# A change to a kernel

A Trainium2 kernel in Tile for eight cores. Each change is traced through the code before it is run; then its result is given, and at the end why.

## The inputs

From the reference program:

~~~python
kernel_name = 'mk_prb_d2_jaxref_r4_662963'
~~~

The reference program's inputs, by name, type and shape, before any split over the cores:

~~~text
L0_attn_x: bfloat16 [8, 512, 256]
L0_attn_w_down_q: bfloat16 [128, 256]
L0_attn_w_down_kv: bfloat16 [128, 256]
L0_attn_w_up_q: bfloat16 [1024, 128]
L0_attn_w_up_k: bfloat16 [1024, 128]
L0_attn_w_up_v: bfloat16 [1024, 128]
L0_attn_w_out: bfloat16 [256, 1024]
L0_attn_ln_scale: bfloat16 [256]
L0_attn_ln_bias: bfloat16 [256]
L0_ffn_w1: bfloat16 [1024, 256]
L0_ffn_b1: bfloat16 [1024]
L0_ffn_w2: bfloat16 [256, 1024]
L0_ffn_b2: bfloat16 [256]
L1_attn_Wq: bfloat16 [256, 256]
L1_attn_Wk: bfloat16 [256, 256]
L1_attn_Wv: bfloat16 [256, 256]
L1_attn_Wo: bfloat16 [256, 256]
L1_ffn_Wg: bfloat16 [256, 8]
L1_ffn_bg: bfloat16 [8]
L1_ffn_W1: bfloat16 [8, 256, 1024]
L1_ffn_b1: bfloat16 [8, 1024]
L1_ffn_W2: bfloat16 [8, 1024, 256]
L1_ffn_b2: bfloat16 [8, 256]
~~~

## The kernel

This version passes the check below.

~~~python
import numpy as np
import concourse.bass as bass
from concourse import mybir
F32 = mybir.dt.float32
F32R = mybir.dt.float32r
BF = mybir.dt.bfloat16
FH = mybir.dt.float16
A = mybir.AluOpType
AF = mybir.ActivationFunctionType
AX = mybir.AxisListType.X
S, D, H, DH, NP = 512, 256, 16, 64, 8
EPS = 1e-5
def input_shard_spec():
    return {"L0_attn_x": (("core_a", "core_b", "hbm"), None, None)}
def _rope_tables():
    inv = 1.0 / 10000.0 ** (np.arange(0, 64, 2, dtype=np.float32) / 64)
    fr = np.outer(np.arange(S, dtype=np.float32), inv)
    cos = np.concatenate([np.cos(fr), np.cos(fr)], -1)[:, ::2].T
    sin = np.concatenate([np.sin(fr), np.sin(fr)], -1)[:, ::2].T
    ct = np.concatenate([cos] * 4, 0)
    st = np.concatenate([-sin, sin, -sin, sin], 0)
    return ct.astype(np.float32), st.astype(np.float32)
def kernel(tc, ins, outs):
    nc = tc.nc
    ACT, DVE, POOL, PE = nc.scalar, nc.vector, nc.gpsimd, nc.tensor
    ct_np, st_np = _rope_tables()
    rope_d = nc.inline_tensor(np.stack([ct_np, st_np], 1))
    ident_d = nc.inline_tensor(np.eye(128, dtype=np.float32))
    bdm = np.zeros((128, 4, 17), np.float32)
    for h in range(4):
        bdm[32 * h : 32 * h + 32, h] = 1
    tri = (np.arange(128)[:, None] <= np.arange(128)[None, :]).astype(np.float32)
    mask_d = nc.inline_tensor(np.concatenate([bdm.reshape(128, 68), tri], 1))
    pi = np.arange(128)
    ohm = np.zeros((128, 512), np.float32)
    ohm[:, 0:128] = pi[:, None] % 16 == pi[None, :] % 16
    ohm[:, 128:256] = pi[:, None] < pi[None, :]
    ohm[:, 256:320] = (pi[:, None] // 16 == (np.arange(64) % 8)[None, :])
    ohm[:, 320:328] = np.arange(8)[None, :]
    ohm[:, 328:336] = pi[:, None] + 128 * np.arange(8)[None, :]
    ohm[:, 336:344] = 1
    route_d = nc.inline_tensor(ohm)
    iota_d = nc.inline_tensor(np.broadcast_to(np.arange(512, dtype=np.float16), (128, 512)).copy())
    from contextlib import ExitStack
    with ExitStack() as es:
        cp = es.enter_context(tc.sbuf_pool(name="const", bufs=1))
        l0_es = es.enter_context(ExitStack())
        lp = l0_es.enter_context(tc.sbuf_pool(name="l0", bufs=1))
        early_es = l0_es.enter_context(ExitStack())
        ep = early_es.enter_context(tc.sbuf_pool(name="early", bufs=1))
        ps2 = es.enter_context(tc.psum_pool(name="ps2", bufs=2))
        ps1 = es.enter_context(tc.psum_pool(name="ps1", bufs=2))
        psS = es.enter_context(tc.psum_pool(name="psS", bufs=2))
        def P2(name="p2"):
            return ps2.tile([128, 2, 512], F32, name="p2")
        def P1(shape=None, dt=F32):
            return ps1.tile(shape or [128, 512], dt, name="p1")
        alt = [0]
        def PA(shape=None, dt=F32):
            alt[0] ^= 1
            return P1(shape, dt) if alt[0] else PS(shape, dt)
        def PS(shape=None, dt=F32):
            return psS.tile(shape or [128, 512], dt, name="s")
        def sb(shape, dt, name):
            return cp.tile(shape, dt, name=name)
        def l0(shape, dt, name, **kw):
            return lp.tile(shape, dt, name=name, **kw)
        def el(shape, dt, name):
            return ep.tile(shape, dt, name=name)
        flip = [0]
        def evac(out, in_, eng=None):
            if eng is None:
                flip[0] ^= 1
                eng = "v" if flip[0] else "s"
            if eng == "v":
                DVE.tensor_copy(out, in_)
            else:
                ACT.copy(out, in_)
        xb = el([128, 4, D], BF, "xb")
        nc.sync.dma_start(out=xb[:], in_=ins["L0_attn_x"][0].rearrange("(t p) d -> p t d", p=128))
        identf = sb([128, 128], F32, "identf")
        nc.scalar.dma_start(out=identf[:], in_=ident_d[:, :])
        wdn = el([128, 2, D], BF, "wdn")
        nc.scalar.dma_start(out=wdn[:, 0, :], in_=ins["L0_attn_w_down_q"][:, :])
        nc.scalar.dma_start(out=wdn[:, 1, :], in_=ins["L0_attn_w_down_kv"][:, :])
        vec = el([128, 128], BF, "vec")
        nc.scalar.dma_start(out=vec[0:64, :], in_=ins["L1_ffn_b1"][:, :].rearrange("e (f p) -> (e f) p", p=128))
        nc.scalar.dma_start(out=vec[64:72, :], in_=ins["L0_ffn_b1"][:].rearrange("(f p) -> f p", p=128))
        nc.scalar.dma_start(out=vec[72:74, :], in_=ins["L0_attn_ln_scale"][:].rearrange("(f p) -> f p", p=128))
        nc.scalar.dma_start(out=vec[74:76, :], in_=ins["L0_attn_ln_bias"][:].rearrange("(f p) -> f p", p=128))
        wup = []
        for nm in ("q", "k", "v"):
            t = el([128, 8, 128], BF, "wup" + nm)
            nc.sync.dma_start(out=t[:], in_=ins["L0_attn_w_up_" + nm][:, :].rearrange("(a p) c -> p a c", p=128))
            wup.append(t)
        rope = l0([128, 2, S], F32, "rope")
        nc.sync.dma_start(out=rope[:], in_=rope_d[:, :, :])
        w1 = el([128, 8, D], BF, "w1")
        nc.sync.dma_start(out=w1[:], in_=ins["L0_ffn_w1"][:, :].rearrange("(a p) d -> p a d", p=128))
        w2 = el([128, 2, 1024], BF, "w2")
        nc.sync.dma_start(out=w2[:], in_=ins["L0_ffn_w2"][:, :].rearrange("(a p) d -> p a d", p=128))
        wout = el([128, 2, 1024], BF, "wout")
        nc.sync.dma_start(out=wout[:], in_=ins["L0_attn_w_out"][:, :].rearrange("(a p) d -> p a d", p=128))
        b2row = sb([1, D], BF, "b2row")
        nc.sync.dma_start(out=b2row[:], in_=ins["L0_ffn_b2"][:].rearrange("(o d) -> o d", o=1))
        wl1 = el([128, 4, 2, D], BF, "wl1")
        for i, nm in enumerate(("Wq", "Wk", "Wv", "Wo")):
            nc.sync.dma_start(out=wl1[:, i], in_=ins["L1_attn_" + nm][:, :].rearrange("(a p) d -> p a d", p=128))
        wg = sb([128, 2, 8], BF, "wg")
        nc.sync.dma_start(out=wg[:], in_=ins["L1_ffn_Wg"][:, :].rearrange("(a p) e -> p a e", p=128))
        bgr = sb([1, 8], BF, "bgr")
        nc.sync.dma_start(out=bgr[:], in_=ins["L1_ffn_bg"][:].rearrange("(o d) -> o d", o=1))
        b2e = sb([8, D], BF, "b2e")
        nc.sync.dma_start(out=b2e[:], in_=ins["L1_ffn_b2"][:, :])
        masks = sb([128, 196], F32, "masks")
        nc.sync.dma_start(out=masks[:], in_=mask_d[:, :])
        route = sb([128, 512], F32, "route")
        nc.sync.dma_start(out=route[:], in_=route_d[:, :])
        iota = sb([128, 512], FH, "iota")
        nc.sync.dma_start(out=iota[:], in_=iota_d[:, :])
        W1 = sb([128, 8, 2, 1024], BF, "W1")
        W2 = sb([128, 8, 8, D], BF, "W2")
        for e in range(8):
            nc.sync.dma_start(out=W1[:, e], in_=ins["L1_ffn_W1"][e].rearrange("(a p) f -> p a f", p=128))
            nc.sync.dma_start(out=W2[:, e], in_=ins["L1_ffn_W2"][e].rearrange("(a p) d -> p a d", p=128))
        identb = sb([128, 128], BF, "identb")
        ACT.copy(identb[:], identf[:])
        identh = sb([128, 128], FH, "identh")
        POOL.tensor_copy(identh[:], identf[:])
        onesb = sb([1, 128], BF, "onesb")
        POOL.memset(onesb[:], 1.0)
        vaug = l0([128, 4, H, 65], BF, "vaug")
        POOL.memset(vaug[:, :, :, 64:65], 1.0)
        trib = sb([128, 128], BF, "trib")
        POOL.tensor_copy(trib[:], route[:, 128:256])
        trib2 = sb([128, 128], BF, "trib2")
        POOL.tensor_copy(trib2[:], masks[:, 68:196])
        onesq = sb([128, 128], BF, "onesq")
        POOL.memset(onesq[:], 1.0)
        mhalf = sb([128, 4], F32, "mhalf")
        POOL.memset(mhalf[:], -0.5)
        st6 = sb([128, 4, 6], F32, "st6")
        mv = sb([128, 4, 2], F32, "mv")
        for t in range(4):
            DVE.bn_stats(st6[:, t], xb[:, t])
            DVE.bn_aggr(mv[:, t], st6[:, t])
        ve = sb([128, 4], F32, "ve")
        r1 = sb([128, 4], F32, "r1")
        r2 = sb([128, 4], F32, "r2")
        DVE.tensor_scalar(ve[:], mv[:, :, 1], EPS, None, op0=A.add)
        POOL.tensor_tensor(r1[:], ve[:], mhalf[:], op=A.pow)
        DVE.tensor_tensor(r2[:], r1[:], r1[:], op=A.mult)
        DVE.tensor_tensor(r2[:], r2[:], mv[:, :, 1], op=A.mult)
        DVE.tensor_scalar(r2[:], r2[:], EPS, None, op0=A.add)
        POOL.tensor_tensor(r2[:], r2[:], mhalf[:], op=A.pow)
        xn = el([128, 4, D], F32, "xn")
        xnh = el([128, 4, D], FH, "xnh")
        xh = el([128, 4, D], F32, "xh")
        xr = sb([128, 4, D], F32, "xr")
        for t in range(4):
            DVE.tensor_scalar(xn[:, t], xb[:, t], mv[:, t, 0:1], r1[:, t : t + 1], op0=A.subtract, op1=A.mult)
            DVE.tensor_scalar(xh[:, t], xn[:, t], r2[:, t : t + 1], None, op0=A.mult)
        vecp = PA([128, 128], BF)
        PE.transpose(vecp[:, 0:76], vec[0:76, :], identb[0:76, 0:76])
        vecT = sb([128, 76], F32, "vecT")
        ACT.copy(vecT[:], vecp[:, 0:76])
        hT = el([128, 2, S], F32, "hT")
        for k in range(2):
            p = PA()
            for t in range(4):
                PE.transpose(p[:, t * 128 : t * 128 + 128], xh[:, t, k * 128 : k * 128 + 128], identf[:])
            ACT.activation(hT[:, k], p[:], AF.Identity, scale=vecT[:, 72 + k : 73 + k], bias=vecT[:, 74 + k : 75 + k])
        wdT = el([128, 2, 2, 128], F32, "wdT")
        p = PA([128, 512], BF)
        for i in range(2):
            for k in range(2):
                PE.transpose(p[:, (2 * i + k) * 128 : (2 * i + k) * 128 + 128], wdn[:, i, k * 128 : k * 128 + 128], identb[:])
        DVE.tensor_copy(wdT[:], p[:].rearrange("p (a b c) -> p a b c", a=2, b=2))
        cT = []
        for i in range(2):
            p = PA()
            for k in range(2):
                PE.matmul(p[:], lhsT=wdT[:, i, k], rhs=hT[:, k], start=k == 0, stop=k == 1)
            c = l0([128, S], F32R, f"cT{i}")
            ACT.copy(c[:], p[:])
            cT.append(c)
        wuT = []
        for i in range(2):
            t = l0([128, 2, H, 2, 32], F32R, f"wuT{i}")
            for half in range(2):
                p = PA([128, 512], BF)
                for a in range(4):
                    PE.transpose(p[:, a * 128 : a * 128 + 128], wup[i][:, half * 4 + a, :], identb[:])
                pv = p[:].rearrange("p (h j two) -> p h two j", h=8, two=2)
                DVE.tensor_copy(t[:, 0, half * 8 : half * 8 + 8], pv)
                ACT.copy(t[:, 1, half * 8 : half * 8 + 8, 0], pv[:, :, 1])
                ACT.copy(t[:, 1, half * 8 : half * 8 + 8, 1], pv[:, :, 0])
            wuT.append(t)
        wvT = el([128, 1024], F32R, "wvT")
        for half in range(2):
            p = PA([128, 512], BF)
            for a in range(4):
                PE.transpose(p[:, a * 128 : a * 128 + 128], wup[2][:, half * 4 + a, :], identb[:])
            ACT.copy(wvT[:, half * 512 : half * 512 + 512], p[:])
        for t in range(4):
            p = P2()
            for half in range(2):
                PE.matmul(p[:, half], lhsT=cT[1][:, t * 128 : t * 128 + 128], rhs=wvT[:, half * 512 : half * 512 + 512], start=True, stop=True)
            ACT.copy(vaug[:, t, :, 0:64], p[:].rearrange("p a (h d) -> p (a h) d", d=64))
        xnT = el([128, 2, S], FH, "xnT")
        for t in range(4):
            POOL.tensor_copy(xnh[:, t], xn[:, t])
            POOL.tensor_tensor(xr[:, t], xn[:, t], xb[:, t], op=A.add)
        for k in range(2):
            p = PA([128, 512], FH)
            for t in range(4):
                PE.transpose(p[:, t * 128 : t * 128 + 128], xnh[:, t, k * 128 : k * 128 + 128], identh[:])
            ACT.copy(xnT[:, k], p[:])
        qk = [[None] * NP, [None] * NP]
        def make_qk(pr, i):
            src = []
            ts = []
            for v in range(2):
                p = P1()
                PE.matmul(p[:], lhsT=wuT[i][:, v, 2 * pr : 2 * pr + 2], rhs=cT[i][:], start=True, stop=True)
                t = l0([128, S], F32, "t%d%d" % (i, v), bufs=2 - i)
                if i == 0:
                    DVE.tensor_tensor(t[:], p[:], rope[:, v], op=A.mult)
                else:
                    ACT.copy(t[:], p[:])
                    POOL.tensor_tensor(t[:], t[:], rope[:, v], op=A.mult)
                ts.append(t)
            r = l0([128, S], F32R, "qk%d" % i, bufs=3)
            POOL.tensor_tensor(r[:], ts[0][:], ts[1][:], op=A.add)
            qk[i][pr] = r
        make_qk(0, 1)
        make_qk(0, 0)
        a1 = sb([128, 8], F32, "a1")
        DVE.tensor_reduce(a1[:], w1[:], axis=AX, op=A.add, apply_absolute_value=True)
        DVE.tensor_scalar(a1[:], a1[:], 1.0 / 256, None, op0=A.mult)
        s1 = w1
        ACT.sign(w1[:], w1[:])
        s2 = el([128, 2, 1024], FH, "s2")
        ACT.sign(s2[:], w2[:])
        a2 = sb([128, 2], F32, "a2")
        DVE.tensor_reduce(a2[:], w2[:], axis=AX, op=A.add, apply_absolute_value=True)
        DVE.tensor_scalar(a2[:], a2[:], 1.0 / 1024, None, op0=A.mult)
        for k in range(2):
            DVE.tensor_scalar(s2[:, k], s2[:, k], a2[:, k : k + 1], None, op0=A.mult)
        s1T = el([128, 2, 1024], FH, "s1T")
        for k in range(2):
            for half in range(2):
                p = PA([128, 512], BF)
                for a in range(4):
                    PE.transpose(p[:, a * 128 : a * 128 + 128], s1[:, half * 4 + a, k * 128 : k * 128 + 128], identb[:])
                evac(s1T[:, k, half * 512 : half * 512 + 512], p[:])
        s2T = el([128, 8, D], FH, "xh")
        woT = l0([128, 8, D], FH, "woT")
        for f in range(0, 8, 2):
            p = PA([128, 512], FH)
            for j in range(2):
                for k in range(2):
                    PE.transpose(p[:, (2 * j + k) * 128 : (2 * j + k) * 128 + 128], s2[:, k, (f + j) * 128 : (f + j) * 128 + 128], identh[:])
            evac(s2T[:, f : f + 2], p[:].rearrange("p (a b) -> p a b", a=2))
            p = PA([128, 512], BF)
            for j in range(2):
                for k in range(2):
                    PE.transpose(p[:, (2 * j + k) * 128 : (2 * j + k) * 128 + 128], wout[:, k, (f + j) * 128 : (f + j) * 128 + 128], identb[:])
            evac(woT[:, f : f + 2], p[:].rearrange("p (a b) -> p a b", a=2))
        gT = el([128, 8, S], FH, "gT")
        for f in range(8):
            p = PA()
            for k in range(2):
                PE.matmul(p[:], lhsT=s1T[:, k, f * 128 : f * 128 + 128], rhs=xnT[:, k], start=k == 0, stop=k == 1)
            ACT.activation(gT[:, f], p[:], AF.Gelu, scale=a1[:, f : f + 1], bias=vecT[:, 64 + f : 65 + f])
        for t in range(4):
            p = PA([128, D])
            for f in range(8):
                PE.matmul(p[:], lhsT=gT[:, f, t * 128 : t * 128 + 128], rhs=s2T[:, f], start=f == 0, stop=False)
            PE.matmul(p[:], lhsT=onesb[:], rhs=b2row[:], start=False, stop=True)
            DVE.tensor_tensor(xr[:, t], p[:], xr[:, t], op=A.add)
        wl1T = sb([128, 2, 1024], BF, "wl1T")
        for k in range(2):
            for half in range(2):
                p = PA([128, 512], BF)
                for j in range(2):
                    for a in range(2):
                        PE.transpose(p[:, (2 * j + a) * 128 : (2 * j + a) * 128 + 128], wl1[:, 2 * half + j, a, k * 128 : k * 128 + 128], identb[:])
                evac(wl1T[:, k, half * 512 : half * 512 + 512], p[:])
        early_es.close()
        wp = l0_es.enter_context(tc.sbuf_pool(name="late", bufs=1, reuse_waits="tile"))
        M = l0([128, NP, 4, 2], BF, "M")
        o_sb = wp.tile([128, 4, 1024], FH, name="o_sb")
        PTs = {}
        def do_s(pr, u):
            qt, hh = divmod(u, 2)
            q, k = qk[0][pr], qk[1][pr]
            p = PS()
            PE.matmul(p[:], lhsT=q[64 * hh : 64 * hh + 64, qt * 128 : qt * 128 + 128], rhs=k[64 * hh : 64 * hh + 64, :], start=True, stop=True)
            DVE.tensor_reduce(M[:, pr, qt, hh : hh + 1], p[:], axis=AX, op=A.max, negate=True)
        def do_t(pr, kt):
            q, k = qk[0][pr], qk[1][pr]
            p = P2()
            for hh in range(2):
                PE.matmul(p[:, hh], lhsT=k[64 * hh : 64 * hh + 64, kt * 128 : kt * 128 + 128], rhs=q[64 * hh : 64 * hh + 64, :], start=True, stop=False)
            for hh in range(2):
                for qt in range(4):
                    PE.matmul(p[:, hh, qt * 128 : qt * 128 + 128], lhsT=M[:, pr, qt, hh : hh + 1].to_broadcast([128, 128]), rhs=identb[:], start=False, stop=qt == 3)
            e = wp.tile([128, 2, S], BF, name="PT", bufs=8)
            ACT.activation(e[:], p[:], AF.Exp, scale=0.125)
            PTs[pr, kt] = e
        def do_pv(pr, hh):
            h = 2 * pr + hh
            p = P1([128, 4, 65])
            for qt in range(4):
                for kt in range(4):
                    PE.matmul(p[:, qt], lhsT=PTs[pr, kt][:, hh, qt * 128 : qt * 128 + 128], rhs=vaug[:, kt, h], start=kt == 0, stop=kt == 3)
            rc = wp.tile([128, 4], F32, name="rc", bufs=4)
            DVE.reciprocal(rc[:], p[:, :, 64])
            if hh == 0:
                DVE.tensor_tensor(o_sb[:, :, h * 64 : h * 64 + 64], p[:, :, 0:64], rc[:].unsqueeze(2).to_broadcast([128, 4, 64]), op=A.mult)
            else:
                for qt in range(4):
                    ACT.activation(o_sb[:, qt, h * 64 : h * 64 + 64], p[:, qt, 0:64], AF.Copy, scale=rc[:, qt : qt + 1])
        make_qk(1, 1)
        make_qk(1, 0)
        for u in range(8):
            do_s(0, u)
        for pr in range(NP + 1):
            for u in range(4):
                if pr < NP:
                    do_t(pr, u)
                if pr + 1 < NP:
                    do_s(pr + 1, 2 * u)
                    do_s(pr + 1, 2 * u + 1)
                if u < 2 and pr + 2 < NP:
                    make_qk(pr + 2, 1 - u)
                if u >= 2 and pr >= 1:
                    do_pv(pr - 1, u - 2)
        oT = wp.tile([128, 8, S], FH, name="oT")
        for f in range(8):
            p = PA([128, 512], FH)
            for t in range(4):
                PE.transpose(p[:, t * 128 : t * 128 + 128], o_sb[:, t, f * 128 : f * 128 + 128], identh[:])
            evac(oT[:, f], p[:])
        x1 = sb([128, 4, D], F32, "x1")
        mv2 = sb([128, 4, 2], F32, "mv2")
        for t in range(4):
            p = PA([128, D])
            for f in range(8):
                PE.matmul(p[:], lhsT=oT[:, f, t * 128 : t * 128 + 128], rhs=woT[:, f], start=f == 0, stop=f == 7)
            DVE.tensor_tensor(x1[:, t], p[:], xr[:, t], op=A.add)
        l0_es.close()
        wp = es.enter_context(tc.sbuf_pool(name="l1", bufs=1, reuse_waits="tile"))
        lv = wp.tile([128, 4, H, 17], BF, name="lv")
        POOL.memset(lv[:, :, :, 16:17], 1.0)
        lqk = wp.tile([128, 4, 2, H, 32], BF, name="lqk")
        POOL.memset(lqk[:], 0.0)
        ytmp = [wp.tile([128, 2, 512], FH, name="ytmp%d" % i) for i in range(2)]
        for i in range(2):
            POOL.memset(ytmp[i][:], 0.0)
        rr = wp.tile([128, 4], F32, name="rr")
        y = wp.tile([128, 4, D], F32, name="y")
        yb = wp.tile([128, 4, D], FH, name="yb")
        yTh = wp.tile([128, 2, S], FH, name="yTh")
        yTl = wp.tile([128, 2, S], FH, name="yTl")
        mx8 = wp.tile([128, 4, 8], F32, name="mx8")
        ix = wp.tile([128, 4, 8], mybir.dt.uint16, name="ix")
        for t in range(4):
            DVE.bn_stats(st6[:, t], x1[:, t])
            DVE.bn_aggr(mv2[:, t], st6[:, t])
            DVE.tensor_scalar(ve[:, t : t + 1], mv2[:, t, 1:2], EPS, None, op0=A.add)
            POOL.tensor_tensor(rr[:, t : t + 1], ve[:, t : t + 1], mhalf[:, t : t + 1], op=A.pow)
            DVE.tensor_scalar(y[:, t], x1[:, t], mv2[:, t, 0:1], rr[:, t : t + 1], op0=A.subtract, op1=A.mult)
            ACT.copy(yb[:, t], y[:, t])
            p = PA([128, 2, 128])
            ts = slice(t * 128, t * 128 + 128)
            for k in range(2):
                PE.transpose(p[:, k], y[:, t, k * 128 : k * 128 + 128], identf[:])
            ACT.copy(yTh[:, :, ts], p[:])
            DVE.tensor_tensor(yTl[:, :, ts], p[:], yTh[:, :, ts], op=A.subtract)
            p = PA([128, 8])
            for k in range(2):
                PE.matmul(p[:], lhsT=yTh[:, k, ts], rhs=wg[:, k], start=k == 0, stop=False)
                PE.matmul(p[:], lhsT=yTl[:, k, ts], rhs=wg[:, k], start=False, stop=False)
            PE.matmul(p[:], lhsT=onesb[:], rhs=bgr[:], start=False, stop=True)
            DVE.max(mx8[:, t], p[:])
            DVE.max_index(ix[:, t], mx8[:, t], p[:])
        sel = wp.tile([128, 4, 8], F32, name="sel")
        ixf = wp.tile([128, 4, 2], F32, name="ixf")
        eq = wp.tile([128, 2, 4, 8], F32, name="eq")
        DVE.tensor_copy(ixf[:], ix[:, :, 0:2])
        e8 = route[:, 320:328].unsqueeze(1).to_broadcast([128, 4, 8])
        for w in range(2):
            DVE.tensor_tensor(eq[:, w], e8, ixf[:, :, w : w + 1].to_broadcast([128, 4, 8]), op=A.is_equal)
        selb = wp.tile([128, 4, 8], BF, name="selb")
        DVE.tensor_tensor(selb[:], eq[:, 0], eq[:, 1], op=A.add)
        p = PA([128, 5, 8])
        for t in (4, 0, 1, 2, 3):
            last = 3 if t == 4 else t
            for j in range(last + 1):
                PE.matmul(p[:, t], lhsT=(trib if j == t else onesq)[:], rhs=selb[:, j], start=j == 0, stop=j == last)
        cnt = wp.tile([1, 8], mybir.dt.int32, name="cnt")
        DVE.tensor_scalar(cnt[:], p[0:1, 4], 1.0, None, op0=A.max)
        posm = wp.tile([128, 4, 8], F32, name="posm")
        DVE.tensor_tensor(sel[:], eq[:, 0], eq[:, 1], op=A.add)
        DVE.scalar_tensor_tensor(posm[:], p[:, 0:4], 1.0, sel[:], op0=A.add, op1=A.mult)
        DVE.tensor_scalar(posm[:], posm[:], -1.0, None, op0=A.add)
        shp = {}
        for eng, key in ((DVE, "dve"), (PE, "pe"), (ACT, "act")):
            nr = [eng.alloc_register("%s_n%d" % (key, e)) for e in range(8)]
            one = eng.alloc_register("%s_one" % key)
            eng.reg_mov(one, 1)
            eng.load(nr, cnt[0:1, 0:8])
            for h in range(2):
                es4 = range(4 * h, 4 * h + 4)
                eng.move_shape([eng.shape_register(e) for e in es4], [[(one, nr[e]), (one, one), (one, one), (one, one)] for e in es4])
            for e in range(8):
                shp[key, e] = [eng.shape_register(e), eng.shape_register(8 + e)]
            if key == "act":
                two, big = eng.alloc_register("act_two"), eng.alloc_register("act_big")
                eng.reg_mov(two, 2)
                eng.reg_mov(big, 512)
                for h in range(2):
                    es4 = range(4 * h, 4 * h + 4)
                    eng.move_shape([eng.shape_register(8 + e) for e in es4], [[(one, nr[e]), (big, two), (one, one), (one, one)] for e in es4])
        nf = wp.tile([128, 8], F32, name="nf")
        off = wp.tile([128, 9], F32, name="off")
        offi = wp.tile([1, 8], mybir.dt.int32, name="offi")
        gsl = wp.tile([128, 4, 8], F32, name="gsl")
        slots = wp.tile([128, 2, 4], F32, name="slots")
        slotb = wp.tile([128, 2, 4], FH, name="slotb")
        sbc = wp.tile([128, 2, S], FH, name="sbc")
        ssel = wp.tile([128, 8, S], FH, name="ssel")
        offr = []
        def slot_setup():
            DVE.tensor_copy(nf[:], pcnt[:, 4])
            DVE.memset(off[:, 0:1], 0.0)
            DVE.tensor_tensor_scan(off[:, 1:9], route[:, 336:344], nf[:], 0.0, op0=A.mult, op1=A.add)
            DVE.tensor_copy(offi[:], off[0:1, 0:8])
            DVE.tensor_tensor(gsl[:], pcnt[:, 0:4], off[:, 0:8].unsqueeze(1).to_broadcast([128, 4, 8]), op=A.add)
            for w in range(2):
                DVE.tensor_tensor(eq[:, w], eq[:, w], gsl[:], op=A.mult)
            DVE.tensor_reduce(slots[:], eq[:], axis=AX, op=A.add)
            DVE.tensor_copy(slotb[:], slots[:])
            for e in range(8):
                offr.append(POOL.value_load(offi[0:1, e : e + 1], min_val=0, max_val=1024))
        def slot_rows():
            p = PA([128, 2, S], FH)
            for w in range(2):
                for t in range(4):
                    PE.transpose(p[:, w, t * 128 : t * 128 + 128], slotb[:, w, t : t + 1].to_broadcast([128, 128]), identh[:])
            DVE.tensor_copy(sbc[:], p[:])
        def slot_onehot(c):
            sq = wp.tile([128, 2, S], FH, name="sq", bufs=2)
            DVE.tensor_scalar(sq[:], sbc[:], route[:, 328 + c : 329 + c], None, op0=A.is_equal)
            POOL.tensor_tensor(ssel[:, c], sq[:, 0], sq[:, 1], op=A.add)
        pcnt = p
        slot_setup()
        selT = wp.tile([8, S], BF, name="selT")
        lT = wp.tile([128, 2, 4, S], BF, name="lT")
        bd = wp.tile([128, 3, 4, 68], BF, name="bd")
        bdf = wp.tile([128, 2, 4, 68], F32, name="bdf")
        bdmask = masks[:, 0:68].unsqueeze(1).to_broadcast([128, 4, 68])
        trim = masks[:, 68:196].unsqueeze(1).to_broadcast([128, 4, 128])
        trimb = trib2[:].unsqueeze(1).to_broadcast([128, 4, 128])
        AT = wp.tile([128, 4, 4, 4, 128], BF, name="AT")
        lo = wp.tile([128, 4, D], BF, name="lo")
        loT = wp.tile([128, 2, S], BF, name="loT")
        acc = wp.tile([128, 4, D], F32, name="acc")
        def lin_proj(t):
            p = P2()
            for k in range(2):
                PE.matmul(p[:, 0], lhsT=yTh[:, k, t * 128 : t * 128 + 128], rhs=wl1T[:, k, 0:512], start=k == 0, stop=k == 1)
            for k in range(2):
                PE.matmul(p[:, 1, 0:256], lhsT=yTh[:, k, t * 128 : t * 128 + 128], rhs=wl1T[:, k, 512:768], start=k == 0, stop=k == 1)
            m = wp.tile([128, 512], F32, name="elm", bufs=2)
            ACT.activation(m[:], p[:, 0], AF.Relu, scale=-1.0)
            ACT.activation(m[:], m[:], AF.Exp, scale=-1.0)
            DVE.scalar_tensor_tensor(lqk[:, t, :, :, 0:16].rearrange("p a h d -> p (a h) d"), p[:, 0].rearrange("p (h d) -> p h d", d=16), 0.0, m[:].rearrange("p (h d) -> p h d", d=16), op0=A.max, op1=A.add)
            ACT.copy(lv[:, t, :, 0:16], p[:, 1, 0:256].rearrange("p (h d) -> p h d", d=16))
        def lin_tr(g):
            for i in range(2):
                p = PA([128, 512], BF)
                for t in range(4):
                    PE.transpose(p[:, t * 128 : t * 128 + 128], lqk[:, t, i, 4 * g : 4 * g + 4], identb[:])
                evac(lT[:, i, g], p[:])
        def lin_state(c):
            p = PA([128, 4, 68])
            for g in range(4):
                PE.matmul(p[:, g], lhsT=lqk[:, c, 1, 4 * g : 4 * g + 4], rhs=lv[:, c, 4 * g : 4 * g + 4], start=True, stop=True)
            if c == 0:
                DVE.tensor_tensor(bdf[:, 0], p[:], bdmask, op=A.mult)
                POOL.tensor_copy(bd[:, 0], bdf[:, 0])
            else:
                tmp = wp.tile([128, 4, 68], F32, name="bdt", bufs=2)
                DVE.tensor_tensor(tmp[:], p[:], bdmask, op=A.mult)
                POOL.tensor_tensor(bdf[:, c % 2], tmp[:], bdf[:, (c + 1) % 2], op=A.add)
                POOL.tensor_copy(bd[:, c], bdf[:, c % 2])
        def lin_a(g, hp):
            p = P2()
            for c in range(4):
                for hh in range(2):
                    b = 32 * (2 * hp + hh)
                    PE.matmul(p[:, hh, c * 128 : c * 128 + 128], lhsT=lT[b : b + 32, 1, g, c * 128 : c * 128 + 128], rhs=lT[b : b + 32, 0, g, c * 128 : c * 128 + 128], start=True, stop=True, tile_position=(b, 0))
            DVE.tensor_tensor(AT[:, g, 2 * hp], p[:, 0].rearrange("p (c t) -> p c t", c=4), trim, op=A.mult)
            at = wp.tile([128, 4, 128], BF, name="at", bufs=2)
            ACT.copy(at[:], p[:, 1].rearrange("p (c t) -> p c t", c=4))
            POOL.tensor_tensor(AT[:, g, 2 * hp + 1], at[:], trimb, op=A.mult)
        def lin_o(c):
            p = PA([128, H, 17])
            for g in range(4):
                if c:
                    PE.matmul(p[:, 4 * g : 4 * g + 4], lhsT=lT[:, 0, g, c * 128 : c * 128 + 128], rhs=bd[:, c - 1, g], start=True, stop=False)
                for hh in range(4):
                    PE.matmul(p[:, 4 * g + hh], lhsT=AT[:, g, hh, c], rhs=lv[:, c, 4 * g + hh], start=c == 0, stop=c == 0 or hh == 3)
            dn = wp.tile([128, H], F32, name="dn", bufs=2)
            DVE.tensor_scalar(dn[:], p[:, :, 16], 1e-6, None, op0=A.max)
            DVE.reciprocal(dn[:], dn[:])
            DVE.tensor_tensor(lo[:, c].rearrange("p (h d) -> p h d", d=16), p[:, :, 0:16], dn[:].unsqueeze(2).to_broadcast([128, H, 16]), op=A.mult)
        def lin_out():
            p = PA([8, 512])
            for t in range(4):
                PE.transpose(p[:, t * 128 : t * 128 + 128], sel[:, t], identf[:])
            ACT.copy(selT[:], p[:])
            for k in range(2):
                p = PA([128, 512], BF)
                for t in range(4):
                    PE.transpose(p[:, t * 128 : t * 128 + 128], lo[:, t, k * 128 : k * 128 + 128], identb[:])
                evac(loT[:, k], p[:])
            for t in range(4):
                p = PA([128, D])
                for k in range(2):
                    PE.matmul(p[:], lhsT=loT[:, k, t * 128 : t * 128 + 128], rhs=wl1T[:, k, 768:1024], start=k == 0, stop=False)
                PE.matmul(p[:], lhsT=selT[:, t * 128 : t * 128 + 128], rhs=b2e[:], start=False, stop=True)
                DVE.tensor_tensor(acc[:, t], p[:], x1[:, t], op=A.add)
        ob = wp.tile([128, 4, D], BF, name="ob")
        yT2 = wp.tile([128, 2, 1536], FH, name="yT2")
        ysl = wp.tile([128, 8, D], FH, name="ysl")
        xgs, hts = {}, {}
        def moe_gather(e):
            rp, rd, ra = shp["pe", e], shp["dve", e], shp["act", e]
            selm = wp.tile([128, 4, S], BF, name="selm", bufs=1)
            for t in range(4):
                DVE.tensor_scalar(selm[:, t].shape_from_register(rd[0]), iota[:].shape_from_register(rd[0]), posm[:, t, e : e + 1], None, op0=A.is_equal)
            pg = P2()
            for k in range(2):
                for t in range(4):
                    PE.matmul(pg[:, k].shape_from_register(rp[0]), lhsT=yb[:, t, k * 128 : k * 128 + 128], rhs=selm[:, t].shape_from_register(rp[0]), start=t == 0, stop=t == 3)
            xg = wp.tile([128, 2, S], BF, name="xg", bufs=2)
            ACT.activation(xg[:].shape_from_register(ra[1]), pg[:].shape_from_register(ra[1]), AF.Copy)
            xgs[e] = xg
        def moe_up(e):
            rp, rd, ra = shp["pe", e], shp["dve", e], shp["act", e]
            xg = xgs[e]
            hTe = wp.tile([128, 8, S], BF, name="hTe", bufs=2)
            for f in range(8):
                p = PA()
                for k in range(2):
                    PE.matmul(p[:].shape_from_register(rp[0]), lhsT=W1[:, e, k, f * 128 : f * 128 + 128], rhs=xg[:, k].shape_from_register(rp[0]), start=k == 0, stop=k == 1)
                bias = vecT[:, 8 * e + f : 8 * e + f + 1]
                if f % 2:
                    ACT.activation(hTe[:, f].shape_from_register(ra[0]), p[:].shape_from_register(ra[0]), AF.Relu, bias=bias)
                else:
                    DVE.tensor_scalar(hTe[:, f].shape_from_register(rd[0]), p[:].shape_from_register(rd[0]), bias, 0.0, op0=A.add, op1=A.max)
            hts[e] = hTe
        def moe_down(e):
            rp, ra = shp["pe", e], shp["act", e]
            hTe = hts[e]
            py = P2()
            for k in range(2):
                for f in range(8):
                    PE.matmul(py[:, k].shape_from_register(rp[0]), lhsT=W2[:, e, f, k * 128 : k * 128 + 128], rhs=hTe[:, f].shape_from_register(rp[0]), start=f == 0, stop=f == 7)
            yt = ytmp[e % 2]
            ACT.activation(yt[:].shape_from_register(ra[1]), py[:].shape_from_register(ra[1]), AF.Copy)
            POOL.tensor_copy(yT2[:, :, bass.ds(offr[e], 512)], yt[:])
        side = {
            0: lambda: [lin_tr(2), lin_tr(3), lin_state(0), lin_state(1)],
            1: lambda: [lin_state(2), lin_a(0, 0), lin_a(0, 1)],
            2: lambda: [lin_a(1, 0), lin_a(1, 1)],
            3: lambda: [lin_a(2, 0), lin_a(2, 1)],
            4: lambda: [lin_a(3, 0), lin_a(3, 1)],
            5: lambda: [lin_o(0), lin_o(1)],
            6: lambda: [lin_o(2), lin_o(3)],
            7: lambda: [lin_out()],
        }
        lin_proj(0)
        lin_proj(1)
        moe_gather(0)
        lin_proj(2)
        lin_proj(3)
        lin_tr(0)
        lin_tr(1)
        for e in range(8):
            moe_up(e)
            if e == 0:
                slot_rows()
            slot_onehot(e)
            if e < 7:
                moe_gather(e + 1)
            side[e]()
            moe_down(e)
        for c in range(8):
            p = PA([128, D], FH)
            for k in range(2):
                PE.transpose(p[:, k * 128 : k * 128 + 128], yT2[:, k, c * 128 : c * 128 + 128], identh[:])
            evac(ysl[:, c], p[:])
        for t in range(4):
            p = PA([128, D])
            for c in range(8):
                PE.matmul(p[:], lhsT=ssel[:, c, t * 128 : t * 128 + 128], rhs=ysl[:, c], start=c == 0, stop=c == 7)
            DVE.tensor_tensor(ob[:, t], p[:], acc[:, t], op=A.add)
        every = W1[:, 0:4].rearrange("p a b (t d) -> p (a b) t d", t=4)
        with tc.collective(replica_groups=[list(range(8))], shared_outs=[W1[:, 0:4]], sems=1) as cc:
            (recv,) = cc.sems
            cc.remote_dma_broadcast_einops(every.rearrange("p r t d -> p r (t d)"), ob[:].rearrange("p t d -> p (t d)"), remote_sem=recv, repeat="R p f -> S p R f")
            cc.wait_inc(recv, 16, acquire=[W1[:, 0:4]])
        for r in range(8):
            eng = (nc.sync, nc.scalar)[r % 2]
            eng.dma_start(out=outs[0][r].rearrange("(t p) d -> p t d", p=128), in_=every[:, r])
~~~

## The check

Each version is built for the chip and then run in the instruction-level simulator with its race detector on. The run must end, and the outputs must be finite and agree with the reference within bounds. A version can fail by a data race, a semaphore race, a deadlock, NaN or inf, wrong values, a read of memory that it has not written, or a refusal by the build. The simulator fills memory that was never written with NaN and refuses most reads of bytes that still belong to an earlier tile. Tile gives a tile its slot at its first write; tiles of one tag take their slots in the order in which the code first writes them, while other ready work may be reordered; a deadlock over slots is found when the kernel is built. The race detector takes semaphore waits and drains, with what follows from them, as order. Queue order serves between TensorE's matmuls and transposes, except in the row-tile case below; on another engine it does not order a compute instruction's write after an earlier compute instruction's read, whatever the distance. It also counts as data races, when nothing orders them, two engines on one PSUM bank and 32-partition quadrant, reads included; two matmuls from different row tiles of one tiling mode into one bank and quadrant; and two Pool instructions in which different Q7 cores both read or both write the same 16 partitions, the cores being counted from each operand's start partition. A wait on an engine's compute instruction covers its earlier compute instructions. Most reads of SBUF or PSUM bytes last written under another tensor's name are refused, padding included.

## Change 1, to the kernel above

~~~diff
--- before.py
+++ after.py
@@ -49,18 +49,12 @@
         early_es = l0_es.enter_context(ExitStack())
         ep = early_es.enter_context(tc.sbuf_pool(name="early", bufs=1))
         ps2 = es.enter_context(tc.psum_pool(name="ps2", bufs=2))
-        ps1 = es.enter_context(tc.psum_pool(name="ps1", bufs=2))
-        psS = es.enter_context(tc.psum_pool(name="psS", bufs=2))
+        pa_es = es.enter_context(ExitStack())
+        pools = {"pa": pa_es.enter_context(tc.psum_pool(name="pa", bufs=4, reuse_waits="tile"))}
         def P2(name="p2"):
             return ps2.tile([128, 2, 512], F32, name="p2")
-        def P1(shape=None, dt=F32):
-            return ps1.tile(shape or [128, 512], dt, name="p1")
-        alt = [0]
         def PA(shape=None, dt=F32):
-            alt[0] ^= 1
-            return P1(shape, dt) if alt[0] else PS(shape, dt)
-        def PS(shape=None, dt=F32):
-            return psS.tile(shape or [128, 512], dt, name="s")
+            return pools["pa"].tile(shape or [128, 512], dt, name="pa")
         def sb(shape, dt, name):
             return cp.tile(shape, dt, name=name)
         def l0(shape, dt, name, **kw):
@@ -217,24 +211,24 @@
                 PE.transpose(p[:, t * 128 : t * 128 + 128], xnh[:, t, k * 128 : k * 128 + 128], identh[:])
             ACT.copy(xnT[:, k], p[:])
         qk = [[None] * NP, [None] * NP]
-        def make_qk(pr, i):
-            src = []
-            ts = []
-            for v in range(2):
-                p = P1()
-                PE.matmul(p[:], lhsT=wuT[i][:, v, 2 * pr : 2 * pr + 2], rhs=cT[i][:], start=True, stop=True)
-                t = l0([128, S], F32, "t%d%d" % (i, v), bufs=2 - i)
-                if i == 0:
-                    DVE.tensor_tensor(t[:], p[:], rope[:, v], op=A.mult)
-                else:
-                    ACT.copy(t[:], p[:])
-                    POOL.tensor_tensor(t[:], t[:], rope[:, v], op=A.mult)
-                ts.append(t)
-            r = l0([128, S], F32R, "qk%d" % i, bufs=3)
-            POOL.tensor_tensor(r[:], ts[0][:], ts[1][:], op=A.add)
-            qk[i][pr] = r
-        make_qk(0, 1)
-        make_qk(0, 0)
+        prods = {}
+        def rope_proj(pr, j, p):
+            i, v = (1, 1, 0, 0)[j], (0, 1, 1, 0)[j]
+            PE.matmul(p[:], lhsT=wuT[i][:, v, 2 * pr : 2 * pr + 2], rhs=cT[i][:], start=True, stop=True)
+            t = l0([128, S], F32, "rp%d" % (j % 2), bufs=2)
+            if j == 3:
+                DVE.tensor_tensor(t[:], p[:], rope[:, v], op=A.mult)
+            else:
+                ACT.copy(t[:], p[:])
+                POOL.tensor_tensor(t[:], t[:], rope[:, v], op=A.mult)
+            if j % 2 == 0:
+                prods[i] = t
+            else:
+                r = l0([128, S], F32R, "qk%d" % i, bufs=4)
+                POOL.tensor_tensor(r[:], prods[i][:], t[:], op=A.add)
+                qk[i][pr] = r
+        for j in range(4):
+            rope_proj(0, j, PA())
         a1 = sb([128, 8], F32, "a1")
         DVE.tensor_reduce(a1[:], w1[:], axis=AX, op=A.add, apply_absolute_value=True)
         DVE.tensor_scalar(a1[:], a1[:], 1.0 / 256, None, op0=A.mult)
@@ -292,29 +286,42 @@
         M = l0([128, NP, 4, 2], BF, "M")
         o_sb = wp.tile([128, 4, 1024], FH, name="o_sb")
         PTs = {}
-        def do_s(pr, u):
-            qt, hh = divmod(u, 2)
-            q, k = qk[0][pr], qk[1][pr]
-            p = PS()
-            PE.matmul(p[:], lhsT=q[64 * hh : 64 * hh + 64, qt * 128 : qt * 128 + 128], rhs=k[64 * hh : 64 * hh + 64, :], start=True, stop=True)
-            DVE.tensor_reduce(M[:, pr, qt, hh : hh + 1], p[:], axis=AX, op=A.max, negate=True)
-        def do_t(pr, kt):
+        pa_es.close()
+        at_es = es.enter_context(ExitStack())
+        psS, psP, psV = [at_es.enter_context(tc.psum_pool(name=n, bufs=1, reuse_waits="tile")) for n in ("psS", "psP", "psV")]
+        def st_mm(pr, kt):
             q, k = qk[0][pr], qk[1][pr]
             p = P2()
             for hh in range(2):
                 PE.matmul(p[:, hh], lhsT=k[64 * hh : 64 * hh + 64, kt * 128 : kt * 128 + 128], rhs=q[64 * hh : 64 * hh + 64, :], start=True, stop=False)
+            return p
+        def s_mm(pr, qt):
+            q, k = qk[0][pr], qk[1][pr]
+            p = psS.tile([128, 2, 512], F32, name="s")
             for hh in range(2):
-                for qt in range(4):
-                    PE.matmul(p[:, hh, qt * 128 : qt * 128 + 128], lhsT=M[:, pr, qt, hh : hh + 1].to_broadcast([128, 128]), rhs=identb[:], start=False, stop=qt == 3)
-            e = wp.tile([128, 2, S], BF, name="PT", bufs=8)
+                PE.matmul(p[:, hh], lhsT=q[64 * hh : 64 * hh + 64, qt * 128 : qt * 128 + 128], rhs=k[64 * hh : 64 * hh + 64, :], start=True, stop=True)
+            DVE.tensor_reduce(M[:, pr, qt], p[:], axis=AX, op=A.max, negate=True)
+        def m_mm(pr, kt, p):
+            for qt in range(4):
+                for half in range(2):
+                    for hh in range(2):
+                        r = 64 * (hh ^ half)
+                        PE.matmul(p[:, hh, qt * 128 + r : qt * 128 + r + 64], lhsT=M[r : r + 64, pr, qt, hh : hh + 1].to_broadcast([64, 128]), rhs=identb[r : r + 64, r : r + 64], start=False, stop=qt == 3 and half == 1)
+            e = wp.tile([128, 2, S], BF, name="PT", bufs=9)
             ACT.activation(e[:], p[:], AF.Exp, scale=0.125)
             PTs[pr, kt] = e
-        def do_pv(pr, hh):
+        pvt = {}
+        def pv_mm(pr, u):
+            hh, half = divmod(u, 2)
             h = 2 * pr + hh
-            p = P1([128, 4, 65])
-            for qt in range(4):
+            if half == 0:
+                pvt[0] = psV.tile([128, 4, 65], F32, name="pv")
+            p = pvt[0]
+            for qt in (2 * half, 2 * half + 1):
                 for kt in range(4):
                     PE.matmul(p[:, qt], lhsT=PTs[pr, kt][:, hh, qt * 128 : qt * 128 + 128], rhs=vaug[:, kt, h], start=kt == 0, stop=kt == 3)
+            if half == 0:
+                return
             rc = wp.tile([128, 4], F32, name="rc", bufs=4)
             DVE.reciprocal(rc[:], p[:, :, 64])
             if hh == 0:
@@ -322,21 +329,23 @@
             else:
                 for qt in range(4):
                     ACT.activation(o_sb[:, qt, h * 64 : h * 64 + 64], p[:, qt, 0:64], AF.Copy, scale=rc[:, qt : qt + 1])
-        make_qk(1, 1)
-        make_qk(1, 0)
-        for u in range(8):
-            do_s(0, u)
-        for pr in range(NP + 1):
-            for u in range(4):
-                if pr < NP:
-                    do_t(pr, u)
-                if pr + 1 < NP:
-                    do_s(pr + 1, 2 * u)
-                    do_s(pr + 1, 2 * u + 1)
-                if u < 2 and pr + 2 < NP:
-                    make_qk(pr + 2, 1 - u)
-                if u >= 2 and pr >= 1:
-                    do_pv(pr - 1, u - 2)
+        with tc.manual_schedule(engines={mybir.EngineType.PE}):
+            for g in range(-6, 4 * (NP + 1)):
+                pr, u = divmod(g, 4)
+                p = None
+                if 0 <= pr < NP:
+                    p = st_mm(pr, u)
+                if 0 <= pr + 1 < NP:
+                    s_mm(pr + 1, u)
+                if p is not None:
+                    m_mm(pr, u, p)
+                P, j = divmod(g + 10, 4)
+                if P < NP:
+                    rope_proj(P, j, psP.tile([128, 512], F32, name="pj"))
+                if pr >= 1:
+                    pv_mm(pr - 1, u)
+        at_es.close()
+        pools["pa"] = es.enter_context(tc.psum_pool(name="pa2", bufs=4, reuse_waits="tile"))
         oT = wp.tile([128, 8, S], FH, name="oT")
         for f in range(8):
             p = PA([128, 512], FH)
~~~

### Trace

1. Hunks in order.
 (a) Pools `ps1` and `psS` go. One pool `pa` (4 one-bank slots) serves `PA`; `P1` and `PS` disappear.
 (b) `make_qk` becomes `rope_proj(pr, j, p)`, with tags `rp0`/`rp1` (2 bufs) and `qk0`/`qk1` (4 bufs, was 3).
 (c) `pa` closes. `psS` (2 banks), `psP` (1) and `psV` (1) open. `st_mm`, `s_mm` and `m_mm` replace `do_s`/`do_t`, and `PT` goes from 8 to 9 bufs.
 (d) `pv_mm` splits a head over two calls.
 (e) The attention loop runs under `manual_schedule` for PE; afterwards `pa2` opens with 4 banks.

2. PSUM total. `ps2` holds 2 slots of `[128, 2, 512]` F32, so 4 banks. Before and after attention `pa` or `pa2` adds 4, making 8. During attention 4 + 2 + 1 + 1 = 8. It fits. The `PA([128, 2, S], FH)` tile of `slot_rows` is 2 × 512 × 2 = 2048 bytes, one bank. No remaining line calls `P1` or `PS`: the later users call `PA` and `P2`.

3. SBUF. The old `t` tiles were 2 tags × 2 bufs plus 2 tags × 1 buf, 6 × 2 KiB = 12 KiB. The new `rp` tiles take 4 × 2 = 8 KiB. `qk` grows by 2 × 2 = 4 KiB, so `l0` is level. `PT` adds 2 KiB to `late`, which holds about 8 + 18 + 8 KiB in space that `early` gave back. `early` held far more: `gT` 8, `wup` 6, and `w1`, `w2`, `wout`, `wl1`, `xn`, `xh`, `hT` at 4 each already exceed 40 KiB. Space closes.

4. Are operands made before use? `(1, 1, 0, 0)[j]` and `(0, 1, 1, 0)[j]` give (1,0), (1,1), (0,1), (0,0): both variants of k, then both of q, summed at j = 1 and j = 3. Pair 0 is made before the loop. At g = -6, `divmod(4, 4)` = (1, 0), so pair 1 runs over g = -6..-3. `s_mm(0, u)` runs at g = -4..-1 and `s_mm(1, 0)` at g = 0. Pair 2 runs over g = -2..1, and `s_mm(2, 0)` comes at g = 4. Pair 7 runs over g = 18..21, and `s_mm(7, 0)` at g = 24. Every `qk` entry exists when indexed.

5. Can the slots close a cycle under the fixed PE order? `qk1` of pair 4 is written at j = 1, g = 7, and needs pair 0's slot, last read by `st_mm(0, 3)` at g = 3. `PT`: at g = 7, `m_mm(1, 3)` makes the eighth live tile while pair 0's four still await `pv_mm(0, 3)`, later in that same trip; 9 slots suffice. `psV`: the tile taken at u = 0 is finished at u = 1, and its normalisation needs no later matmul. `psS` is freed by the DVE reduce alone, and `psP` by ACT or DVE alone. The two `ps2` slots are each freed by the Exp. At g = 35, `pr` = 8 and only `pv_mm(7, 3)` is left. No cycle shows.

6. `s_mm`: hh = 0 reads partitions 0–63 and writes bank 0 of the tile; hh = 1 reads 64–127 and writes bank 1. Each bank receives one row tile. The reduce of `[128, 2, 512]` over X gives `[128, 2]`, matching `M[:, pr, qt]`. Legal and correctly shaped.

7. `m_mm` arithmetic. The bias matmul takes `M[r : r + 64, ...]` against `identb[r : r + 64, r : r + 64]`, so column j of the 64-wide output gets `M[r + j]`. With r = 0 and 64 both halves of each query block are covered: the values equal those of the old K = 128 form. Start flags: `st_mm` cleared each bank with `start=True` over all 512 columns, and the rest add. Values close.

8. `m_mm` banks: does a bank see two row tiles? `r = 64 * (hh ^ half)`. For qt = 0 the issue order is:
 - half 0, hh 0: r = 0, bank 0, columns 0–63
 - half 0, hh 1: r = 64, bank 1, columns 64–127
 - half 1, hh 0: r = 64, bank 0, columns 64–127
 - half 1, hh 1: r = 0, bank 1, columns 0–63

 The operands have 64 partitions starting at 0 or 64, so these are row tiles 0 and 64 of one 64-row mode. Bank 0 is written by the first from row tile 0 and by the third from row tile 64, over all 128 output partitions. Bank 1 is met by both tiles likewise.

9. Does anything order the first and third? Disjoint columns do not help: the Trainium skill's PSUM page says different row tiles may not access one bank at the same time and that software must synchronise them, with collisions raised by bank and quadrant, not address. The alternation over hh only puts one matmul between the two. The third follows the second on row tile 64, but nothing makes the second wait for the first. The TensorE page's in-order matmul completion does not close this either, because matmuls on distinct row groups start about 4 ns apart and overlap, and the check withdraws queue order across row tiles.

10. Might a semaphore wait fall there by chance? Both operands, `M` of pair `pr` and `identb`, are ready before the first bias matmul, and all sixteen write the same tile `p`. No instruction of another engine stands between the four, so no wait arises. Tile gives two TensorE instructions queue order only, and `manual_schedule` fixes an order without adding waits. `st_mm`'s hh = 0 write (row tile 0, bank 0) against the third matmul has the same shape, with `s_mm` in between.

11. Contrast with the replaced code: `do_t` used `M[:, ...]` and the full `identb`, K = 128, which occupies all rows, and its 64-row score matmuls kept hh to bank hh. `lin_a` also keeps one row tile per bank. The pairing in step 8 is therefore new, and it repeats for every qt of all 32 `m_mm` calls.

12. Weighing: space, slots, production order and arithmetic all close. The remaining fault is unordered bias matmuls from row tiles 0 and 64 into one bank and quadrant, present from the first `m_mm(0, 0)` on any schedule. The forecast is a data race reported as a PSUM bank conflict between TensorE row tiles.

Verdict before the run: it fails with a data race (chance of passing: 8 in 100).

### Result

The version failed with a data race.

~~~text
concourse.bass_interp.WorkerRaceCondition: Worker process crashed during simulation: 1 (exit code 1), 2 (exit code 1), 3 (exit code 1), 4 (exit code 1), 5 (exit code 1), 6 (exit code 1), 7 (exit code 1), 8 (exit code 1)
Worker 1 raised bass_rust.PsumBankConflict: PSUM bank conflict (core 0): PE WRITE(p2_622) and the earlier PE WRITE(p2_622) both use PSUM bank 0, partitions 0-31, and nothing orders them: the earlier instruction is PE instruction #350 and engine PE is only synchronized with PE instructions through #343. PSUM collision: two Tensor Engine matmuls from different row tiles (stationary operands at SBUF partitions 0 and 64, tiling mode 64x128) write the same PSUM bank quadrant (partitions 0-127 and 0-127) without ordering. The PE array runs different row tiles of one tiling mode concurrently; on trn2 [cut]
Prior Instruction I-629 :  PE Matmult out=[dt.float32@p2_622_set:[[1024, 128], [1, 64]]] in=[dt.bfloat16@identb_177_set:[[128, 64], [1, 64]], dt.bfloat16@M_557_set:[[64, 64], [0, 128]]] start_tensor_calc=False stop_tensor_calc=False tile_size=(64, 128) tile_position=(0, 0) ldweights=False  layer=timed_kernel
Current Instruction I-631 :  PE Matmult out=[dt.float32@p2_622_set+64:[[1024, 128], [1, 64]]] in=[dt.bfloat16@identb_177_set+8256:[[128, 64], [1, 64]], dt.bfloat16@M_557_set+4096:[[64, 64], [0, 128]]] start_tensor_calc=False stop_tensor_calc=False tile_size=(64, 128) tile_position=(64, 0) ldweights=False  layer=timed_kernel
Prior Instruction Traceback:
File "kernel.py", line 341, in kernel
m_mm(pr, u, p)
File "kernel.py", line 309, in m_mm
PE.matmul(p[:, hh, qt * 128 + r : qt * 128 + r + 64], lhsT=M[r : r + 64, pr, qt, hh : hh + 1].to_broadcast([64, 128]), rhs=identb[r : r + 64, r : r + 64], start=False, stop=qt == 3 and half == 1)
~~~

## Trying a fix

Steps 8 and 9 found it: I-629 (row tile 0) and I-631 (row tile 64) are `m_mm`'s halves 0 and 1 in bank 0. #350 lies beyond the wait through #343. Each bank needs both halves of `M`, so one K = 128 matmul must carry them.

~~~diff
--- before.py
+++ after.py
@@ -304,8 +304,6 @@
         def m_mm(pr, kt, p):
             for qt in range(4):
-                for half in range(2):
-                    for hh in range(2):
-                        r = 64 * (hh ^ half)
-                        PE.matmul(p[:, hh, qt * 128 + r : qt * 128 + r + 64], lhsT=M[r : r + 64, pr, qt, hh : hh + 1].to_broadcast([64, 128]), rhs=identb[r : r + 64, r : r + 64], start=False, stop=qt == 3 and half == 1)
+                for hh in range(2):
+                    PE.matmul(p[:, hh, qt * 128 : qt * 128 + 128], lhsT=M[:, pr, qt, hh : hh + 1].to_broadcast([128, 128]), rhs=identb[:], start=False, stop=qt == 3)
             e = wp.tile([128, 2, S], BF, name="PT", bufs=9)
             ACT.activation(e[:], p[:], AF.Exp, scale=0.125)
~~~

Each bias matmul now spans all 128 rows, so no bank meets both 64-row tiles; `st_mm` and `s_mm` keep row tile `64 * hh` in bank `hh`. The passing kernel used the same operands after 64-row scores. Matmuls per `m_mm` fall from 16 to 8, while tiles, PSUM and SBUF totals stay. The remaining risk is a fault hidden later in the new PE order or in `pa2`; slots and production order close, so passing is likely. Chance of passing: 86 in 100.

The patched version passed the check.

The run confirms that the spanning matmul cures the race and that no other fault the check sees was behind it; the patched version was not run on a chip. It gives up the 64-row split of the bias matmuls and keeps the rest of the change. "must carry them" is too strong: a real wait between the halves would serve too. No other printed line needs mending, and no other hunk was tested alone.

## Why change 1 failed

Two row tiles of one tiling mode must not write one PSUM bank and quadrant without a wait or an explicit drain between them; disjoint columns do not help. The rule comes from the message and the Trainium skill's PSUM page. Before the change the K = 128 form with the full `identb` protected these lines. The hazard is real on a chip too: that page measured error 1004 at four or more fp32 columns, and these have 64.

The trace in hindsight. Steps 8 and 9 decided it; the message prints the first and third matmuls they list. Step 10 overstates: "Both operands ... are ready before the first bias matmul" holds for pairs 0 to 6, because `s_mm(pr + 1, 0)` must first wait for the one `psS` slot. For pair 7 no `s_mm` stands between, so the reduce of `s_mm(7, 3)` may still be pending. That wait would be on DVE and cover only PE instructions issued before this `m_mm`, none of its bias matmuls, so the finding stands. Step 10's second pair, `st_mm` hh = 0 against the third matmul, is not in the message; in the patched version the third matmul is gone, and a bias matmul over all 128 rows follows the score, as in the kernel before the change. The counts of steps 2 to 5 recompute.

To carry over. When matmuls use fewer than all 128 rows, list the row tile, PSUM bank and quadrants of each. Wherever two row tiles of one tiling mode write one bank and quadrant, require a semaphore wait or a drain that orders them; queue order and disjoint columns do not serve.
